# A change to a kernel

A Trainium2 kernel in raw Bass. Each change is traced through the code before it is run; then its result is given, and at the end why.

## The inputs

The reference program's inputs, by name, type and shape:

~~~text
L0_attn_x: float32 [4, 1024, 512]
L0_attn_wq: float32 [512, 512]
L0_attn_wk: float32 [512, 128]
L0_attn_wv: float32 [512, 128]
L0_attn_wo: float32 [512, 512]
L0_attn_gq: float32 [1, 4, 128]
L0_attn_gk: float32 [1, 128]
L0_ffn_gate_w: float32 [32, 512]
L0_ffn_bias: float32 [32]
L0_ffn_w_gate: float32 [32, 256, 512]
L0_ffn_w_up: float32 [32, 256, 512]
L0_ffn_w_down: float32 [32, 512, 256]
L0_ffn_sg: float32 [256, 512]
L0_ffn_su: float32 [256, 512]
L0_ffn_sd: float32 [512, 256]
~~~

## The kernel

This version passes the check below. Parts that the changes do not touch are left out, as marked.

~~~python
from contextlib import ExitStack
import numpy as np
import concourse.bass as bass
from concourse import mybir
F32 = mybir.dt.float32
F32R = mybir.dt.float32r
BF16 = mybir.dt.bfloat16
I32 = mybir.dt.int32
U32 = mybir.dt.uint32
ALU = mybir.AluOpType
ACT = mybir.ActivationFunctionType
AX = mybir.AxisListType
P = 128
B, SEQ, D = 4, 1024, 512
# ... lines 15 to 17 left out
E, TOPK, FF = 32, 6, 256
FB = FF // P
CAP = 192
HALF = CAP // 2
ROUTE_SCALE = 1.5
H, DH = 4, 128
GT = 4
G = NT // GT
GTOK = GT * P
PLACES = 6
XS = 6
SA, SB_ = 12, 16
ROW = D + E
DUMP = TOK
ROWS = TOK + HALF
# ... lines 33 to 44 left out
NORM_AT = (0, 1)
# ... lines 46 to 57 left out
LEAD = 6
WGU, WDN = KB * 2 * FF, FB * D
WALL = WGU + WDN
# ... lines 61 to 106 left out
    for name, shape in (("wqkv", [P, KB, 6 * DH]), ("wo", [P, H, D])):
        for part in ("hi", "lo"):
            tensor = nc.alloc_sbuf_tensor_at(f"{name}_{part}", shape, F32R, offset=at)
            at += 4 * shape[1] * shape[2]
            if name == "wqkv":
                k.wqkv_hi, k.wqkv_lo = (tensor, None) if part == "hi" else (k.wqkv_hi, tensor)
            else:
                k.wo_hi, k.wo_lo = (tensor, None) if part == "hi" else (k.wo_hi, tensor)
    return k
def piece(p):
    g, r = divmod(p, 6)
    kind = ("gate", "up", "down")[r % 3]
    there = g > 0 if kind == "down" else g < G
    return (kind, g - 1 if kind == "down" else g, r // 3) if there else (None, g, 0)
def place_of_group(g):
    return g % PLACES
def staged_buffers(nc, places, name, u, n):
    part = KB * GTOK * 4
    at = (nc.sbuf_base + 31) // 32 * 32
    places.enter_context(nc.sbuf_tensor(f"{name}{u}_{n}", [P, 2 * KB * GTOK], F32))
    hi = nc.alloc_sbuf_tensor_at(f"ht_hi{u}_{n}", [P, KB, GTOK], F32R, offset=at)
    lo = nc.alloc_sbuf_tensor_at(f"ht_lo{u}_{n}", [P, KB, GTOK], F32R, offset=at + part)
    return at, hi, lo
def front(nc, a, k, n, src, acc, accs, htab, slots, staged, raw, xs, w_loaded, y_stored):
    with ExitStack() as ctx:
        sb = lambda name, shape, dt: ctx.enter_context(nc.sbuf_tensor(f"{name}{n}", shape, dt))
        pb = lambda name: ctx.enter_context(nc.psum_tensor(f"{name}{n}", [P, 512], F32))
        sem = lambda name: own_semaphore(nc, k, f"{name}{n}")
        place = {PLACES - 2 + u: staged[u] for u in range(2)}
        for u in range(PLACES - 2):
            place[u] = staged_buffers(nc, ctx, "f_place", u, n)
        ht_hi = [place[u][1] for u in range(PLACES)]
        ht_lo = [place[u][2] for u in range(PLACES)]
        wide = [P, NT, E]
        full = 4 * NT * E
        work_at = (nc.sbuf_base + 31) // 32 * 32
        ctx.enter_context(nc.sbuf_tensor(f"f_work{n}", [P, 8 * NT * E], F32))
        in_work = lambda name, shape, dt, at: nc.alloc_sbuf_tensor_at(f"{name}{n}", shape, dt, offset=work_at + at)
        x = [in_work(f"d_x{u}_", [P, GT, D], F32, u * 2 * full) for u in range(2)]
        h = [in_work(f"d_h{u}_", [P, GT, D], F32, (2 + u) * 2 * full) for u in range(2)]
        t1, t2, t3, t4, t5, score = (in_work(f"r_{name}_", wide, F32, i * full)
                                     for i, name in enumerate(("t1", "t2", "t3", "t4", "t5", "score")))
        slot_a, slot_b, mask = (in_work(f"r_{name}_", wide, BF16, 6 * full + i * full // 2)
                                for i, name in enumerate(("slot_a", "slot_b", "mask")))
        def beside(name, shape, dt, u, at):
            return nc.alloc_sbuf_tensor_at(f"{name}{n}", shape, dt, offset=place[u][0] + at)
        stats = sb("d_stats", [P, GT, 6], F32)
        mv = [sb(f"d_mv{u}_", [P, GT, 2], F32) for u in range(2)]
        std = [sb(f"d_std{u}_", [P, GT], F32) for u in range(2)]
        rstd = [sb(f"d_rstd{u}_", [P, GT], F32) for u in range(2)]
# ... lines 157 to 201 left out
        stats_ready, std_ready, rstd_ready, h_ready = (sem(f"d_{name}_ready") for name in ("stats", "std", "rstd", "h"))
        t_ready, t_hi, t_lo = sem("d_t_ready"), sem("d_t_hi"), sem("d_t_lo")
# ... lines 204 to 213 left out
        tab_done, turned, grouped = sem("r_tab"), sem("r_turned"), sem("r_grouped")
        setup_shared, setup_hi, setup_lo = sem("setup_shared"), sem("setup_hi"), sem("setup_lo")
        router_set = 1 if n == 0 else 0
        if n == 0:
            setup_small, setup_zeroed, setup_dumps = sem("setup_small"), sem("setup_zeroed"), sem("setup_dumps")
        gu_hi = k.shared_hi[:, 0:WGU].rearrange("p (k c) -> p k c", k=KB)
        gu_lo = k.shared_lo[:, 0:WGU].rearrange("p (k c) -> p k c", k=KB)
        dn_hi = k.shared_hi[:, WGU:].rearrange("p (k c) -> p k c", k=FB)
        dn_lo = k.shared_lo[:, WGU:].rearrange("p (k c) -> p k c", k=FB)
        group = lambda ap, g: ap[g * GTOK:(g + 1) * GTOK, :].rearrange("(j p) d -> p j d", p=P)
        half = lambda ap, g, m: group(ap, g)[:, 2 * m:2 * m + 2, :]
        tile = lambda ap, i: ap[i * P:(i + 1) * P, :]
        flat = lambda t: t[:, :, :].rearrange("p t e -> p (t e)")
        by_expert = lambda t: flat(t).rearrange("p (e t) -> p e t", t=NT)
        per_token = lambda ap: ap.rearrange("p (t o) -> p t o", o=1).to_broadcast(wide)
        def at_spots(table, dense):
            count = [0]
            def spot():
                for p in range(6 * G + 6):
                    if table[p] == count[0] and piece(p)[0]:
                        dense(*piece(p))
                count[0] += 1
            return spot
        with nc.Block(no_gpsimd_drain=True) as block:
            @block.sync
            def _(sp):
                def load_x(g):
                    if g >= 2:
                        sp.wait_ge(h_ready, g - 1)
                    for m in range(2):
                        sp.dma_start(x[g % 2][:, 2 * m:2 * m + 2, :], half(src, g, m)).then_inc(x_loaded[g % 2][m], 16)
                def store_h(g):
                    sp.wait_ge(h_ready, g + 1)
                    sp.dma_start(group(htab, g)[:, :, 0:D], h[g % 2][:, :, :]).then_inc(h_stored[g % 2], 16)
                def load_xs(i):
                    if i >= XS:
                        sp.wait_ge(y_stored[i % XS], 16 * (i // XS))
                    sp.dma_start(xs[i % XS][:, :], tile(src, i)).then_inc(xs_loaded[i % XS], 16)
                def store_y(i):
                    sp.wait_ge(y_done, i + 1)
                    sp.dma_start(tile(acc, i), xs[i % XS][:, :]).then_inc(y_stored[i % XS], 16)
                    if 0 <= i - 1 and i - 1 + XS < NT:
                        load_xs(i - 1 + XS)
                def dense(kind, g, b):
                    if kind == "down":
                        store_y(4 * g + 2 * b)
                        store_y(4 * g + 2 * b + 1)
# ... lines 261 to 274 left out
                if n == 0:
                    sp.wait_ge(setup_zeroed, 1)
                    sp.dma_start(htab[DUMP:ROWS, :], zeros[:, :]).then_inc(setup_dumps, 16)
                    for one in accs:
# ... lines 279 to 292 left out
                for u in range(2):
                    sp.wait_ge(up_ready, FB * (PLACES - 2 + u) + FB)
                    for c in range(3):
                        part = slice(c * THIRD, (c + 1) * THIRD)
                        sp.dma_start(raw[u][:, part], a["w_experts"][u, :, part]).then_inc(w_loaded[u][c], 16)
                    spot()
                sp.wait_ge(w_done, 1)
                with nc.allow_non_contiguous_dma(reason="32 weights behind each row of tokens"):
                    sp.dma_start(htab[0:TOK, D:ROW].rearrange("(t p) e -> p t e", p=P), t1[:, :, :]).then_inc(w_stored, 16)
# ... lines 302 to 305 left out
                if n == 0:
                    sp.wait_ge(setup_dumps, 16 * (1 + len(accs)))
            @block.gpsimd
            def _(pool):
                def dense(kind, g, b):
                    if kind == "up":
# ... lines 312 to 316 left out
                        pool.tensor_tensor(in_lo[g % 2][:, b, :], inter[i % 2][:, :], in_hi[g % 2][:, b, :].bitcast(F32),
                                           ALU.subtract).then_inc(ilo_ready, 1)
# ... lines 319 to 328 left out
                pool.tensor_tensor(t1[:, :, :], score[:, :, :], mask[:, :, :], ALU.mult).then_inc(weighed, 1)
                spot()
                pool.wait_ge(inverted, 1)
                pool.tensor_tensor(t1[:, :, :], t1[:, :, :], per_token(per_tok[:, :]), ALU.mult).then_inc(w_done, 1)
                spot()
            @block.scalar
            def _(act):
                def root(g):
                    act.wait_ge(stats_ready, g + 1)
                    act.activation(std[g % 2][:, :], mv[g % 2][:, :, 1], ACT.Sqrt, bias=k.ln_eps[:, :]).then_inc(std_ready, 1)
                def normalise(g):
                    act.wait_ge(rstd_ready, g + 1)
                    if g >= 2:
                        act.wait_ge(h_stored[g % 2], 16 * (g // 2))
                        act.wait_ge(t_ready, 4 * (g - 2) + 4)
                    for j in range(GT):
                        got = act.activation(h[g % 2][:, j, :], x[g % 2][:, j, :], ACT.Identity,
                                             bias=shift[g % 2][:, j:j + 1], scale=rstd[g % 2][:, j:j + 1])
                    got.then_inc(h_ready, 1)
                def turn(g, c):
                    act.wait_ge(t_ready, 4 * g + c + 1)
# ... lines 350 to 353 left out
                    if n == 0 and g == PLACES - 2:
                        act.wait_ge(setup_dumps, 16 * (1 + len(accs)))
# ... lines 356 to 427 left out
            @block.vector
            def _(dve):
                def take_stats(g):
# ... lines 431 to 437 left out
                    for j in range(GT):
                        got = dve.bn_aggr(mv[g % 2][:, j, :], stats[:, j, :])
                    got.then_inc(stats_ready, 1)
                def invert(g):
                    dve.wait_ge(std_ready, g + 1)
                    if g >= 2:
                        dve.wait_ge(h_ready, g - 1)
                    dve.reciprocal(rstd[g % 2][:, :], std[g % 2][:, :])
                    dve.drain()
                    dve.scalar_tensor_tensor(shift[g % 2][:, :], mv[g % 2][:, :, 0], -1.0, rstd[g % 2][:, :],
                                             ALU.mult, ALU.mult).then_inc(rstd_ready, 1)
                def turn(g, c):
                    dve.wait_ge(t_hi, 4 * g + c + 1)
                    at = place_of_group(g)
                    dve.tensor_tensor(ht_lo[at][:, c, :], ps_t[c % 2][:, :], ht_hi[at][:, c, :].bitcast(F32),
                                      ALU.subtract).then_inc(t_lo, 1)
                def take_logits(g):
                    dve.wait_ge(lg_turned, g + 1)
                    dve.tensor_scalar(logits[:, g * GT:(g + 1) * GT, :],
                                      ps_fold[:, 0:GT * E].rearrange("p (j c) -> p j c", j=GT),
                                      1.0, None, ALU.mult).then_inc(lg_taken, 1)
                def dense(kind, g, b):
                    if kind == "up":
# ... lines 461 to 465 left out
                        dve.tensor_tensor(inter[i % 2][:, :], silu[i % 2][:, :], ps_up[:, :], ALU.mult).then_inc(mul_done, 1)
                    if kind == "down":
                        for i in (4 * g + 2 * b, 4 * g + 2 * b + 1):
                            dve.wait_ge(xs_loaded[i % XS], 16 * (i // XS) + 16)
                            dve.wait_ge(d_ready, i + 1)
                            dve.scalar_tensor_tensor(xs[i % XS][:, :], ps_down[i % 2][:, :], 0.5, xs[i % XS][:, :],
                                                     ALU.mult, ALU.add).then_inc(y_done, 1)
                spot = at_spots(DVE_AT, dense)
                if n == 0:
# ... lines 475 to 477 left out
                    dve.tensor_tensor(k.router[:, :, 1, :], raw_router[:, :, :], k.router[:, :, 0, :].bitcast(F32),
                                      ALU.subtract).then_inc(setup_lo, 1)
# ... lines 480 to 482 left out
                for g in range(G):
# ... lines 484 to 491 left out
                    if g == 0:
                        for i, part in enumerate((slice(0, WGU), slice(WGU, WALL))):
                            dve.wait_ge(setup_hi, router_set + 1 + i)
                            got = dve.tensor_tensor(k.shared_lo[:, part], raw_shared[:, part], k.shared_hi[:, part].bitcast(F32),
                                                    ALU.subtract)
# ... lines 497 to 505 left out
                dve.tensor_scalar(t5[:, :, :], t3[:, :, :], 1.0 / 3.0, -0.5, ALU.mult, ALU.add)
# ... lines 507 to 509 left out
                dve.tensor_tensor(t2[:, :, :], t5[:, :, :], t3[:, :, :], ALU.mult)
                dve.drain()
                dve.scalar_tensor_tensor(t5[:, :, :], t2[:, :, :], 1.0, t3[:, :, :], ALU.add, ALU.mult)
# ... lines 513 to 535 left out
                dve.tensor_tensor_scan(flat(t4), flat(seg), flat(t3), 0.0, ALU.mult, ALU.add)
# ... lines 537 to 541 left out
                dve.scalar_tensor_tensor(t4[:, :, :], t5[:, :, :], float(TOPK), t3[:, :, :], ALU.is_le, ALU.mult)
# ... lines 543 to 554 left out
                dve.tensor_tensor_scan(flat(up_to), flat(seg), flat(t2), 0.0, ALU.mult, ALU.add)
                spot()
                dve.drain()
                dve.tensor_tensor(t4[:, :, :], up_to[:, :, :], t2[:, :, :], ALU.subtract)
# ... lines 559 to 567 left out
                dve.scalar_tensor_tensor(t2[:, :, :], t5[:, :, :], float(CAP), mask[:, :, :], ALU.is_le, ALU.mult)
                spot()
                dve.drain()
                dve.scalar_tensor_tensor(t3[:, :, :], t5[:, :, :], -1.0 - NO_SLOT, t2[:, :, :], ALU.add, ALU.mult)
# ... lines 572 to 586 left out
                for t in range(NT):
# ... lines 588 to 597 left out
                    if t == WEIGH_AT:
# ... lines 599 to 603 left out
                        dve.tensor_scalar(per_tok[:, :], top8[:, :, 0:1].rearrange("p t o -> p (t o)"), ROUTE_SCALE * 0.5,
                                          None, ALU.mult).then_inc(inverted, 1)
                    spot()
                for i, (past, of) in enumerate(((t3, 0), (t4, HALF))):
                    dve.tensor_scalar(flat(past)[0:HALF, :], flat(up_to)[0:HALF, :], float(of), dump[:, :],
                                      ALU.subtract, ALU.is_le)
# ... lines 610 to 613 left out
                dve.tensor_scalar(row_of[:, :], tiles_of[:, :], float(NT), dump[:, :], ALU.is_ge, ALU.mult)
                dve.drain()
                dve.scalar_tensor_tensor(row_of[:, :], tiles_of[:, :], float(P), row_of[:, :], ALU.mult, ALU.add)
                dve.memset(slots[:, 2 * E:], 0)
                dve.wait_ge(tail_loaded, 16 * 3)
                dve.wait_ge(tabbed, NT)
                for g in range(E // EG):
                    dve.tensor_tensor(picked[:, g, :, :],
                                      ps_tab[0:SA * EG, g * EG * SB_:(g + 1) * EG * SB_].rearrange("p (s e) -> p s e", e=EG),
                                      diag[:, :, :], ALU.mult)
# ... lines 624 to 629 left out
                dve.tensor_tensor(by_group[:, :, :, :].rearrange("p g a e -> p g (a e)"),
# ... lines 631 to 633 left out
                                  ALU.mult).then_inc(grouped, 1)
# ... lines 635 to 637 left out
                dve.tensor_tensor(slots[:, 0:2 * E].rearrange("s (e h) -> s h e", h=2),
                                  in_halves(ps_cum[0][0:HALF, 0:2 * E]), in_halves(row_of[:, :]), ALU.add)
                spot()
            @block.tensor
            def _(pe):
                def turn(g, c):
                    pe.wait_ge(h_ready, g + 1)
# ... lines 645 to 649 left out
                    got.then_inc(t_ready, 1)
# ... lines 651 to 732 left out
                    pe.wait_ge(ida, t + 1)
                    if t == 0:
                        pe.matmul(ps_tab[0:SA * EG, :], no_slots[:, :], hot_b[0][:, :, :].rearrange("p s e -> p (s e)"),
                                  start=True, stop=False)
                    for g in range(GE):
                        got = pe.matmul(ps_tab[0:SA * EG, g * EG * SB_:(g + 1) * EG * SB_],
                                        part_a[u][:, g, :, :].rearrange("p s e -> p (s e)"),
                                        hot_b[u][:, :, g * EG:(g + 1) * EG],
                                        start=False, stop=t == NT - 1 and g == GE - 1)
                    got.then_inc(tabbed, 1)
                    spot()
                pe.wait_ge(tab_done, 1)
                pe.transpose(ps_tab[0:GE * SB_, 0:SA * EG], table[:, :, :].rearrange("r g b -> r (g b)"),
                             k.ident[0:SA * EG, 0:SA * EG]).then_inc(turned, 1)
                spot()
                pe.wait_ge(tail_loaded, 16 * 3)
                pe.wait_ge(grouped, 1)
                for at in range(SA // 2):
                    got = pe.matmul(ps_cum[0][0:HALF, 0:2 * E], to_slot[:, at, :],
                                    by_group[:, :, :, :].rearrange("p g (h a) e -> p h g a e", h=2)[:, :, :, at, :],
                                    start=at == 0, stop=at == SA // 2 - 1)
                got.then_inc(turned, 1)
                spot()
def routed_experts(nc, a, k, n, htab, acc, slots, raw, xs, w_loaded, y_stored):
    with ExitStack() as ctx:
        sb = lambda name, shape, dt: ctx.enter_context(nc.sbuf_tensor(f"{name}{n}", shape, dt))
        pb = lambda name: ctx.enter_context(nc.psum_tensor(f"{name}{n}", [P, 512], F32))
        sem = lambda name: own_semaphore(nc, k, f"{name}{n}")
        TC = 2 * CAP
        raw = raw + [sb("e_raw2_", [P, WALL], F32)]
        w_hi = [sb(f"e_w_hi{u}_", [P, WALL], F32R) for u in range(2)]
        w_lo = [sb(f"e_w_lo{u}_", [P, WALL], F32R) for u in range(2)]
        xg = [[sb(f"e_xg{r}{q}_", [HALF, ROW], F32) for q in range(2)] for r in range(GATHERED)]
        xt = [sb(f"e_xt{u}_", [P, KB, 2, CAP], F32R) for u in range(2)]
        gate_low, up_low = sb("e_gate_low", [P, FB, CAP], F32), sb("e_up_low", [P, FB, CAP], F32)
        gate_sum, up_sum = sb("e_gate_sum", [P, FB, CAP], F32), sb("e_up_sum", [P, FB, CAP], F32)
        silu = sb("e_silu", [P, TC], F32)
        inter = sb("e_inter", [P, TC], F32)
        in_hi = sb("e_in_hi", [P, TC], F32R)
        in_lo = sb("e_in_lo", [P, TC], F32R)
        y = [[sb(f"e_y{r}{q}_", [HALF, D], F32) for q in range(2)] for r in range(3)]
        ps_t = [pb(f"e_ps_t{i}_") for i in range(2)]
        ps_gate = ctx.enter_context(nc.psum_tensor(f"e_ps_gate{n}", [P, FB * 512], F32))
        ps_up = ctx.enter_context(nc.psum_tensor(f"e_ps_up{n}", [P, FB * 512], F32))
        ps_down = [pb(f"e_ps_down{q}_") for q in range(2)]
        gathered = [sem(f"e_gathered{r}_") for r in range(GATHERED)]
        added = sem("e_added")
        hi_ready, lo_ready = sem("e_hi_ready"), sem("e_lo_ready")
        t_ready, t_hi, t_lo = sem("e_t_ready"), sem("e_t_hi"), sem("e_t_lo")
        gate_ready, up_ready = sem("e_gate_ready"), sem("e_up_ready")
        gate_low_ready, up_low_ready = sem("e_gate_low_ready"), sem("e_up_low_ready")
        gate_sum_ready, up_sum_ready = sem("e_gate_sum_ready"), sem("e_up_sum_ready")
        silu_ready, mul_ready = sem("e_silu_ready"), sem("e_mul_ready")
        ihi_ready, ilo_ready = sem("e_ihi_ready"), sem("e_ilo_ready")
        d_ready, y_ready = sem("e_d_ready"), sem("e_y_ready")
        part = lambda t, c, m: t[:, 2 * c:2 * c + 2, m, :]
        third = lambda t, c: t[:, c * THIRD:(c + 1) * THIRD]
        high, low = (lambda bank, m=m: bank[:, :].rearrange("p (b o) -> p b o", b=FB)[:, :, m * CAP:(m + 1) * CAP]
                     for m in range(2))
        turned = lambda c: ps_t[c][:, 0:TC].rearrange("p (k s) -> p k s", k=2)
        attention_chunks = []
        if n == 0:
            att_loaded, att_hi, att_split = ([sem(f"e_att_loaded{u}_") for u in range(XS)], sem("e_att_hi"),
                                              sem("e_att_split"))
            cut = lambda ap, c: ap.rearrange("p k c -> p (k c)")[:, c * D:(c + 1) * D]
            attention_chunks = [tuple(cut(ap, c) for ap in (hi[:, :, :], lo[:, :, :], from_))
                                for hi, lo, from_, size in ((k.wqkv_hi, k.wqkv_lo, a["w_qkv"], WQKV),
                                                            (k.wo_hi, k.wo_lo, a["w_out"], H * D))
                                for c in range(size // D)]
        with nc.Block(no_gpsimd_drain=True) as block:
            @block.sync
            def _(sp):
                def load_weights(e, c):
                    sp.dma_start(third(raw[e % 3], c), third(a["w_experts"][e, :, :], c)).then_inc(w_loaded[e % 3][c], 16)
                def load_chunk(c):
                    sp.dma_start(xs[c % XS][:, :], attention_chunks[c][2]).then_inc(att_loaded[c % XS], 16)
                for c in range(3):
                    load_weights(2, c)
                for c in range(min(XS, len(attention_chunks))):
                    sp.wait_ge(y_stored[c], 16 * ((NT - 1 - c) // XS + 1))
                    load_chunk(c)
                for e in range(E - 3):
                    for c in range(3):
                        sp.wait_ge(lo_ready, 3 * e + c + 1)
                        load_weights(e + 3, c)
                    if XS <= e + XS - 2 < len(attention_chunks):
                        sp.wait_ge(att_split, e - 1)
                        load_chunk(e + XS - 2)
            @block.gpsimd
            def _(pool):
                def gather(e):
                    for q in range(2):
                        row = bass.IndirectOffsetOnAxis(ap=slots[:, 2 * e + q:2 * e + q + 1], axis=0)
                        pool.indirect_dma_start(xg[e % GATHERED][q][:, :], None, htab, row).then_inc(gathered[e % GATHERED], 16)
                def scatter(e):
                    if e:
                        pool.wait_ge(added, 32 * e)
                    for q in range(2):
                        row = bass.IndirectOffsetOnAxis(ap=slots[:, 2 * e + q:2 * e + q + 1], axis=0)
                        pool.indirect_dma_start(acc, row, y[e % 3][q][:, :], None, compute_op=ALU.add).then_inc(added, 16)
                for e in range(GATHERED):
                    gather(e)
                for u in range(XS):
                    pool.wait_ge(y_stored[u], 16 * ((NT - 1 - u) // XS + 1))
# ... lines 837 to 842 left out
            @block.scalar
            def _(act):
                def split(e, c):
                    act.wait_ge(w_loaded[e % 3][c], 16 * (e // 3) + 16)
                    act.activation(third(w_hi[e % 2], c), third(raw[e % 3], c), ACT.Copy).then_inc(hi_ready, 1)
                def turn(e):
                    for c in range(2):
                        act.wait_ge(t_ready, 2 * e + c + 1)
# ... lines 851 to 871 left out
                def split_chunk(c):
                    hi, lo, from_ = attention_chunks[c]
                    act.wait_ge(att_loaded[c % XS], 16 * (c // XS) + 16)
                    act.activation(hi, xs[c % XS][:, :], ACT.Copy).then_inc(att_hi, 1)
# ... lines 876 to 897 left out
            @block.vector
            def _(dve):
                def split(e, c):
                    dve.wait_ge(hi_ready, 3 * e + c + 1)
                    dve.tensor_tensor(third(w_lo[e % 2], c), third(raw[e % 3], c), third(w_hi[e % 2], c).bitcast(F32),
                                      ALU.subtract).then_inc(lo_ready, 1)
                def turn(e):
                    for c in range(2):
                        dve.wait_ge(t_hi, 2 * e + c + 1)
                        dve.tensor_tensor(part(xt[e % 2], c, 1), turned(c), part(xt[e % 2], c, 0).bitcast(F32),
                                          ALU.subtract).then_inc(t_lo, 1)
# ... lines 909 to 915 left out
                def gate(e):
                    dve.wait_ge(silu_ready, e + 1)
                    dve.tensor_tensor(inter[:, :], silu[:, :], up_sum[:, :, :].rearrange("p b s -> p (b s)"),
                                      ALU.mult).then_inc(mul_ready, 1)
                def split_inner(e):
                    dve.wait_ge(ihi_ready, e + 1)
                    dve.tensor_tensor(in_lo[:, :], inter[:, :], in_hi[:, :].bitcast(F32),
                                      ALU.subtract).then_inc(ilo_ready, 1)
                def split_chunk(c):
                    hi, lo, from_ = attention_chunks[c]
                    dve.wait_ge(att_hi, c + 1)
                    dve.tensor_tensor(lo, xs[c % XS][:, :], hi.bitcast(F32), ALU.subtract).then_inc(att_split, 1)
# ... lines 928 to 946 left out
            @block.tensor
            def _(pe):
                def turn(e):
                    pe.wait_ge(gathered[e % GATHERED], 32 * (e // GATHERED) + 32)
                    for c in range(2):
# ... lines 952 to 959 left out
                        got.then_inc(t_ready, 1)
# ... lines 961 to 999 left out
def attention(nc, a, k, src, dst):
    softmax_scale = DH ** -0.5
    HK = H + 1
# ... lines 1003 to 1005 left out
    with ExitStack() as ctx:
        sb = lambda name, shape, dt: ctx.enter_context(nc.sbuf_tensor(name, shape, dt))
        sem = lambda name: ctx.enter_context(nc.semaphore(name))
# ... lines 1009 to 1018 left out
        mv = [sb(f"q_mv{w}", [P, 2, 2], F32) for w in range(2)]
        std = [sb(f"q_std{w}", [P, 2], F32) for w in range(2)]
        rstd = [sb(f"q_rstd{w}", [P, 2], F32) for w in range(2)]
        ht = [[sb(f"q_ht{part}{u}", [P, KB, P], F32R) for u in range(2)] for part in range(2)]
        raw = [sb(f"q_raw{u}", [P, HK, DH], F32) for u in range(2)]
# ... lines 1024 to 1039 left out
        stats_ready, std_ready, rstd_ready = sem("a_stats"), sem("a_std_ready"), sem("a_rstd_ready")
        h_ready = sem("a_h_ready")
        t_ready, t_hi, t_lo = sem("a_t_ready"), sem("a_t_hi"), sem("a_t_lo")
# ... lines 1043 to 1054 left out
        y_stored = [sem(f"a_y_stored{u}") for u in range(2)]
# ... lines 1056 to 1064 left out
        STEPS = range(-LEAD, NTILES + 1)
        def due(T, m, at, u=0):
            C = T - T % 2 + LEAD + u - 2 * (at // 8)
            return C if at % 8 == T % 2 * H + m and a_tile(C) else None
# ... lines 1069 to 1072 left out
        for T in STEPS:
            for m in range(H):
                for c in quarter(T, m):
                    take_bank(("prob", T, c), (p_lo, first_block(T) + c + 1))
                for u in range(2):
                    if (C := due(T, m, QT_AT[u], u)) is not None:
                        take_bank(("q_turned", C), (qt_lo, C + 1))
                    if u == 0 and (C := due(T, m, KT_AT)) is not None:
# ... lines 1081 to 1083 left out
                for u in range(2):
                    if (C := due(T, m, TURN_AT[u], u)) is not None:
                        take_bank(("turned", C), (t_lo, C + 1))
                    if (C := due(T, m, KV_AT[u], u)) is not None:
                        take_bank(("kv", C), (v_lo, C + 1))
                    if (C := due(T, m, Q_AT[u], u)) is not None:
                        take_bank(("q", C), (raw_ready, C + 1))
        bank = lambda *name: ring[place[name] % 3]
        with nc.Block(no_gpsimd_drain=True) as block:
            @block.sync
            def _(sp):
                def load_x(T):
                    if T >= 2:
                        sp.wait_ge(h_ready, T - 1)
                    sp.dma_start(x[T % 2][:, :], src[T * P:(T + 1) * P, :]).then_inc(x_loaded[T % 2], 16)
                def load_res(T):
                    if T >= 2:
                        sp.wait_ge(y_stored[T % 2], 16 * (T // 2))
                    sp.dma_start(res[T % 2][:, :], src[T * P:(T + 1) * P, :]).then_inc(r_loaded[T % 2], 16)
                def store(T):
                    sp.wait_ge(y_done, T + 1)
                    sp.dma_start(dst[T * P:(T + 1) * P, :], res[T % 2][:, :]).then_inc(y_stored[T % 2], 16)
# ... lines 1106 to 1109 left out
                for T in range(2, LEAD + 2):
# ... lines 1111 to 1113 left out
                for T in range(NTILES):
                    if T % 2 == 0 and a_tile(T + LEAD + 2):
                        load_x(T + LEAD + 2)
                        load_x(T + LEAD + 3)
# ... lines 1118 to 1120 left out
                for u in range(2):
                    sp.wait_ge(y_stored[u], 16 * (NTILES // 2))
            @block.scalar
            def _(act):
                def roots(T):
                    w, o = (T + LEAD) // 2 % 2, (T + 2) // 2 % 2
# ... lines 1127 to 1130 left out
                    if a_tile(T + LEAD):
                        act.wait_ge(stats_ready, (T + LEAD) // 2 + 1)
                        act.activation(std[w][:, :], mv[w][:, :, 1], ACT.Sqrt, bias=k.ln_eps[:, :]).then_inc(std_ready, 1)
                def turn(T):
                    act.wait_ge(t_ready, T + 1)
                    act.activation(ht[0][T % 2][:, :, :].rearrange("p k t -> p (k t)"), bank("turned", T)[:, :],
                                   ACT.Copy).then_inc(t_hi, 1)
                def unload_kv(T):
# ... lines 1139 to 1141 left out
                    act.activation(raw[T % 2][:, H, :], bank("kv", T)[:, 0:DH], ACT.Copy)
                    act.activation(v[0][:, batch_slot(T), T % NQ, :], bank("kv", T)[:, DH:2 * DH], ACT.Copy).then_inc(v_hi, 1)
                def unload_q(T):
                    act.wait_ge(q_ready, T + 1)
                    act.activation(raw[T % 2][:, 0:H, :].rearrange("p m d -> p (m d)"), bank("q", T)[:, :],
                                   ACT.Copy).then_inc(raw_ready, 1)
                def square(T):
                    act.drain()
                    for m in range(HK):
                        got = act.activation(rot[T % 2][:, m, :], raw[T % 2][:, m, :], ACT.Square,
# ... lines 1152 to 1174 left out
                for T in STEPS:
                    if T % 2 == 0:
                        roots(T)
                    for m in range(H):
# ... lines 1179 to 1182 left out
                        for u in range(2):
                            if (C := due(T, m, QT_AT[u], u)) is not None:
                                turn_q(C)
                            if u == 0 and (C := due(T, m, KT_AT)) is not None:
                                turn_k(C)
                        if 0 <= T * H + m + EXP_AHEAD < NHEADS:
                            soften(T * H + m + EXP_AHEAD)
                        for u in range(2):
                            if (C := due(T, m, TURN_AT[u], u)) is not None:
                                turn(C)
                            if (C := due(T, m, KV_AT[u], u)) is not None:
                                unload_kv(C)
                            if (C := due(T, m, Q_AT[u], u)) is not None:
                                unload_q(C)
                            if (C := due(T, m, SQUARE_AT[u], u)) is not None:
                                square(C)
            @block.vector
            def _(dve):
                def take_stats(T):
                    dve.wait_ge(x_loaded[T % 2], 16 * (T // 2) + 16)
                    dve.bn_stats(stats[T % 2][:, :], x[T % 2][:, :])
                def add_stats(T):
                    w = T // 2 % 2
                    dve.drain()
                    dve.bn_aggr(mv[w][:, 0, :], stats[0][:, :])
                    dve.bn_aggr(mv[w][:, 1, :], stats[1][:, :]).then_inc(stats_ready, 1)
                def invert_std(T):
                    dve.wait_ge(std_ready, T // 2 + 1)
                    dve.reciprocal(rstd[T // 2 % 2][:, :], std[T // 2 % 2][:, :]).then_inc(rstd_ready, 1)
                def invert_rms(T):
                    w = T // 2 % 2
                    dve.wait_ge(rms_ready, T // 2 + 1)
                    dve.reciprocal(inv_rms[w][:, :, :], rms[w][:, :, :])
                    dve.drain()
                    dve.tensor_scalar(q_scale[:, T % QSLOTS:T % QSLOTS + 2, :], inv_rms[w][:, :, 0:H], softmax_scale, None,
                                      ALU.mult)
                def scale_k(T):
                    dve.drain()
                    dve.tensor_scalar(rot[T % 2][:, H, :], rot[T % 2][:, H, :], inv_rms[T // 2 % 2][:, T % 2, H:HK], None,
                                      ALU.mult).then_inc(rot_ready, 1)
                def add_rotated(T):
                    dve.wait_ge(sin_ready, T + 1)
                    dve.wait_ge(squared, T + 1)
                    dve.tensor_tensor(rot[T % 2][:, :, :], gained[:, :, :], by_sin[:, :, :], ALU.add).then_inc(rot_added, 1)
                def turn(T):
                    dve.wait_ge(t_hi, T + 1)
                    dve.tensor_tensor(ht[1][T % 2][:, :, :].rearrange("p k t -> p (k t)"), bank("turned", T)[:, :],
                                      ht[0][T % 2][:, :, :].rearrange("p k t -> p (k t)").bitcast(F32),
                                      ALU.subtract).then_inc(t_lo, 1)
                def unload_v(T):
                    dve.wait_ge(v_hi, T + 1)
                    dve.tensor_tensor(v[1][:, batch_slot(T), T % NQ, :], bank("kv", T)[:, DH:2 * DH],
                                      v[0][:, batch_slot(T), T % NQ, :].bitcast(F32), ALU.subtract).then_inc(v_lo, 1)
                def turn_q(T):
                    dve.wait_ge(qt_hi, T + 1)
                    dve.tensor_tensor(qt[1][:, T % QSLOTS, :, :], bank("q_turned", T)[:, :].rearrange("p (m t) -> p m t", m=H),
                                      qt[0][:, T % QSLOTS, :, :].bitcast(F32), ALU.subtract).then_inc(qt_lo, 1)
                def turn_k(T):
                    dve.wait_ge(kt_hi, T // 2 + 1)
                    cols = slice((T % NQ) * P, (T % NQ + 2) * P)
                    dve.tensor_tensor(kt_[1][:, batch_slot(T), cols], bank("k_turned", T)[:, 0:2 * P],
                                      kt_[0][:, batch_slot(T), cols].bitcast(F32), ALU.subtract).then_inc(kt_lo, 1)
                def maximum(i):
# ... lines 1246 to 1249 left out
                    dve.tensor_scalar(neg_max[:, u:u + 1], top[:, u:u + 1], q_scale[:, i // H % QSLOTS, i % H:i % H + 1],
                                      -1.0, ALU.mult, ALU.mult).then_inc(m_ready, 1)
# ... lines 1252 to 1255 left out
                def turn_prob(T, c):
                    g = first_block(T) + c
                    dve.wait_ge(p_hi, g + 1)
                    dve.tensor_tensor(pt[1][g % 3][:, :], bank("prob", T, c)[:, :], pt[0][g % 3][:, :].bitcast(F32),
                                      ALU.subtract).then_inc(p_lo, 1)
                def collect(T):
                    dve.wait_ge(o_hi, T + 1)
                    dve.tensor_tensor(ot[1][:, :], ps_o[:, :], ot[0][:, :].bitcast(F32), ALU.subtract).then_inc(o_lo, 1)
                def add_residual(T):
                    dve.wait_ge(r_loaded[T % 2], 16 * (T // 2) + 16)
                    dve.wait_ge(out_ready, T + 1)
                    dve.tensor_tensor(res[T % 2][:, :], bank("out", T)[:, :], res[T % 2][:, :], ALU.add).then_inc(y_done, 1)
                take_stats(0)
                take_stats(1)
                add_stats(0)
                for T in STEPS:
                    for m in range(H):
                        if m == 0 and a_tile(T - 1):
                            collect(T - 1)
                        if T % 2 == 0 and m == 0:
                            if a_tile(T + LEAD):
                                invert_std(T + LEAD)
                            if a_tile(T + 2):
                                invert_rms(T + 2)
                        if m == RES_AT and a_tile(T - 1):
                            add_residual(T - 1)
                        if 0 <= T * H + m + EXP_AHEAD < NHEADS:
                            maximum(T * H + m + EXP_AHEAD)
                        for c in quarter(T, m):
                            turn_prob(T, c)
                        if 0 <= T * H + m + EXP_AHEAD - 1 < NHEADS:
                            invert(T * H + m + EXP_AHEAD - 1)
                        for u in range(2):
                            if (C := due(T, m, ROT_AT[u], u)) is not None:
                                add_rotated(C)
                            if (C := due(T, m, SCALE_K_AT[u], u)) is not None:
                                scale_k(C)
                            if (C := due(T, m, QT_AT[u], u)) is not None:
                                turn_q(C)
                            if u == 0 and (C := due(T, m, KT_AT)) is not None:
                                turn_k(C)
                        for u in range(2):
                            if (C := due(T, m, TURN_AT[u], u)) is not None:
                                turn(C)
                            if (C := due(T, m, KV_AT[u], u)) is not None:
                                unload_v(C)
                            if (C := due(T, m, STATS_AT[u] - 8, u)) is not None:
                                take_stats(C)
                                if u == 1:
                                    add_stats(C - 1)
            @block.gpsimd
            def _(pool):
                def normalise_x(T):
                    if T % 2 == 0:
                        pool.wait_ge(rstd_ready, T // 2 + 1)
                    if T >= 2:
                        pool.wait_ge(t_ready, T - 1)
                    w = T // 2 % 2
                    pool.tensor_scalar(h[T % 2][:, :], x[T % 2][:, :], mv[w][:, T % 2, 0:1], rstd[w][:, T % 2:T % 2 + 1],
                                       ALU.subtract, ALU.mult).then_inc(h_ready, 1)
                def gain(T):
# ... lines 1317 to 1321 left out
                    pool.tensor_tensor(gained[:, :, :], raw[T % 2][:, :, :], gains[:, :, :], ALU.mult)
                def by_sines(T):
                    j = T % NQ
                    pool.drain()
                    for m in range(2):
                        one, other = slice(m * half, (m + 1) * half), slice((1 - m) * half, (2 - m) * half)
                        pool.tensor_tensor(by_sin[:, :, one], gained[:, :, other],
                                           sin[:, j:j + 1, one].to_broadcast([P, HK, half]), ALU.mult)
                def by_cosines(T):
                    j = T % NQ
                    pool.drain()
                    for m in range(2):
                        one = slice(m * half, (m + 1) * half)
                        got = pool.tensor_tensor(gained[:, :, one], gained[:, :, one],
                                                 cos[:, j:j + 1, :].to_broadcast([P, HK, half]), ALU.mult)
                    got.then_inc(sin_ready, 1)
                def normalise_prob(i):
                    u = i % RING
                    pool.wait_ge(inv_ready, i + 1)
                    pool.tensor_scalar(prob[:, u, 0:width(i)], prob[:, u, 0:width(i)], inv[:, u:u + 1],
                                       1.0, ALU.mult, ALU.mult).then_inc(p_ready, 1)
                for T in STEPS:
                    for m in range(H):
                        if 0 <= T * H + m + EXP_AHEAD - 1 < NHEADS:
                            normalise_prob(T * H + m + EXP_AHEAD - 1)
                        for u in range(2):
                            if (C := due(T, m, GAIN_AT[u], u)) is not None:
                                gain(C)
                            if (C := due(T, m, SIN_AT[u], u)) is not None:
                                by_sines(C)
                            if (C := due(T, m, COS_AT[u], u)) is not None:
                                by_cosines(C)
                            if (C := due(T, m, NORM_AT[u], u)) is not None:
                                normalise_x(C)
            @block.tensor
            def _(pe):
                def claim(*name):
                    n = place[name]
                    if n >= 3:
                        pe.wait_ge(*freed_by[n - 3])
                def turn(T):
                    claim("turned", T)
                    pe.wait_ge(h_ready, T + 1)
                    for c in range(KB):
                        got = pe.transpose(bank("turned", T)[:, c * P:(c + 1) * P], h[T % 2][:, c * P:(c + 1) * P], k.ident[:, :])
                    got.then_inc(t_ready, 1)
                def project(T, what, at, n, ready):
                    claim(what, T)
                    pe.wait_ge(t_lo, T + 1)
                    for c in range(KB):
                        got = split_products(pe, bank(what, T)[:, 0:n], (ht[0][T % 2][:, c, :], ht[1][T % 2][:, c, :]),
                                             (k.wqkv_hi[:, c, at:at + n], k.wqkv_lo[:, c, at:at + n]), c == 0, c == KB - 1)
                    got.then_inc(ready, 1)
                def turn_q(T):
                    claim("q_turned", T)
                    pe.wait_ge(rot_ready, T + 1)
# ... lines 1378 to 1430 left out
                for T in STEPS:
                    for m in range(H):
# ... lines 1433 to 1436 left out
                        for u in range(2):
                            if (C := due(T, m, QT_AT[u], u)) is not None:
                                turn_q(C)
                            if u == 0 and (C := due(T, m, KT_AT)) is not None:
# ... lines 1441 to 1444 left out
                            output(T - 1)
                        for u in range(2):
                            if (C := due(T, m, TURN_AT[u], u)) is not None:
                                turn(C)
                            if (C := due(T, m, KV_AT[u], u)) is not None:
                                project(C, "kv", H * DH, 2 * DH, kv_ready)
                            if (C := due(T, m, Q_AT[u], u)) is not None:
                                project(C, "q", 0, H * DH, q_ready)
                    if a_tile(T):
                        for c in range(max(keys(T) - VALUES_BEHIND, 0), keys(T)):
                            values(T, c)
def build_program(nc, a, out):
    with ExitStack() as ctx:
        k = allocate_kept(nc, ctx)
        htab = nc.dram_tensor("htab", [ROWS, ROW], F32).ap()
        x1 = nc.dram_tensor("x_after_ffn", [ROWS, D], F32).ap()
        x2 = nc.dram_tensor("x_after_attention", [TOK, D], F32).ap()
        def ffn(n, src, acc):
            with nc.sbuf_tensor(f"slots{n}", [HALF, 2 * E + 4], U32) as slots, ExitStack() as places:
                staged = [staged_buffers(nc, places, "place", PLACES - 2 + u, n) for u in range(2)]
                raw = [nc.alloc_sbuf_tensor_at(f"e_raw{u}_{n}", [P, WALL], F32, offset=staged[u][0]) for u in range(2)]
                xs = [places.enter_context(nc.sbuf_tensor(f"d_xs{u}_{n}", [P, D], F32)) for u in range(XS)]
                w_loaded = [[own_semaphore(nc, k, f"e_w_loaded{r}{c}_{n}") for c in range(3)] for r in range(3)]
                y_stored = [own_semaphore(nc, k, f"d_y_stored{u}_{n}") for u in range(XS)]
                front(nc, a, k, n, src, acc, (x1, out), htab, slots, staged, raw, xs, w_loaded, y_stored)
                routed_experts(nc, a, k, n, htab, acc, slots, raw, xs, w_loaded, y_stored)
        ffn(0, a["x"], x1)
        attention(nc, a, k, x1, x2)
        ffn(1, x2, out)
def constants():
    tok = np.arange(TOK).reshape(NT, P)
    part, col = np.arange(P)[:, None], np.arange(P)[None, :]
    seg = np.ones((P, NT, E), np.float32)
    seg[:, :, 0] = 0.0
    diag = np.zeros((SA, EG, SB_, EG), np.float32)
    for e in range(EG):
        diag[:, e, :, e] = 1.0
    to_slot = np.zeros((GE * SB_, SA // 2, HALF), np.float32)
    for a in range(SA // 2):
        to_slot[:, a, a * SB_:(a + 1) * SB_] = np.tile(np.eye(SB_), (GE, 1))
    dims = np.arange(DH // 2)
    ang = np.power(np.float32(2500.0), (-dims / (DH // 2)).astype(np.float32)).astype(np.float32)
    rad = np.arange(SEQ).astype(np.float32)[:, None] * ang[None, :]
    turn = lambda t: np.ascontiguousarray(t.astype(np.float32).reshape(NQ, P, DH // 2).transpose(1, 0, 2))
    return {
        "ident": np.eye(P, dtype=np.float32),
        "causal": np.where(col > part, np.float32(-1e30), np.float32(0)).astype(np.float32),
        "upto": (part <= col).astype(np.float32),
        "seg": seg,
        "iota_a": np.broadcast_to(np.arange(SA, dtype=np.float32)[:, None], (P, SA, E)).copy(),
# ... lines 1495 to 1535 left out
~~~

## The check

Each version is built for the chip and then run in the instruction-level simulator with its race detector on. The run must end, and the outputs must be finite and agree with the reference within bounds. A version can fail by a data race, a semaphore race, a deadlock, NaN or inf, wrong values, a read of memory that it has not written, or a refusal by the build. The simulator fills memory that was never written with NaN and refuses most reads of bytes that still belong to an earlier tile.

## Change 1, to the kernel above

~~~diff
--- before.py
+++ after.py
@@ -127,7 +127,7 @@
     hi = nc.alloc_sbuf_tensor_at(f"ht_hi{u}_{n}", [P, KB, GTOK], F32R, offset=at)
     lo = nc.alloc_sbuf_tensor_at(f"ht_lo{u}_{n}", [P, KB, GTOK], F32R, offset=at + part)
     return at, hi, lo
-def front(nc, a, k, n, src, acc, accs, htab, slots, staged, raw, xs, w_loaded, y_stored):
+def front(nc, block, a, k, n, src, acc, accs, htab, slots, staged, raw, xs, w_loaded, y_stored):
     with ExitStack() as ctx:
         sb = lambda name, shape, dt: ctx.enter_context(nc.sbuf_tensor(f"{name}{n}", shape, dt))
         pb = lambda name: ctx.enter_context(nc.psum_tensor(f"{name}{n}", [P, 512], F32))
@@ -234,7 +234,7 @@
                         dense(*piece(p))
                 count[0] += 1
             return spot
-        with nc.Block(no_gpsimd_drain=True) as block:
+        if True:
             @block.sync
             def _(sp):
                 def load_x(g):
@@ -753,7 +753,7 @@
                                     start=at == 0, stop=at == SA // 2 - 1)
                 got.then_inc(turned, 1)
                 spot()
-def routed_experts(nc, a, k, n, htab, acc, slots, raw, xs, w_loaded, y_stored):
+def routed_experts(nc, block, a, k, n, htab, acc, slots, raw, xs, w_loaded, y_stored):
     with ExitStack() as ctx:
         sb = lambda name, shape, dt: ctx.enter_context(nc.sbuf_tensor(f"{name}{n}", shape, dt))
         pb = lambda name: ctx.enter_context(nc.psum_tensor(f"{name}{n}", [P, 512], F32))
@@ -799,7 +799,7 @@
                                 for hi, lo, from_, size in ((k.wqkv_hi, k.wqkv_lo, a["w_qkv"], WQKV),
                                                             (k.wo_hi, k.wo_lo, a["w_out"], H * D))
                                 for c in range(size // D)]
-        with nc.Block(no_gpsimd_drain=True) as block:
+        if True:
             @block.sync
             def _(sp):
                 def load_weights(e, c):
@@ -1466,8 +1466,9 @@
                 xs = [places.enter_context(nc.sbuf_tensor(f"d_xs{u}_{n}", [P, D], F32)) for u in range(XS)]
                 w_loaded = [[own_semaphore(nc, k, f"e_w_loaded{r}{c}_{n}") for c in range(3)] for r in range(3)]
                 y_stored = [own_semaphore(nc, k, f"d_y_stored{u}_{n}") for u in range(XS)]
-                front(nc, a, k, n, src, acc, (x1, out), htab, slots, staged, raw, xs, w_loaded, y_stored)
-                routed_experts(nc, a, k, n, htab, acc, slots, raw, xs, w_loaded, y_stored)
+                with nc.Block(no_gpsimd_drain=True) as block:
+                  front(nc, block, a, k, n, src, acc, (x1, out), htab, slots, staged, raw, xs, w_loaded, y_stored)
+                  routed_experts(nc, block, a, k, n, htab, acc, slots, raw, xs, w_loaded, y_stored)
         ffn(0, a["x"], x1)
         attention(nc, a, k, x1, x2)
         ffn(1, x2, out)
~~~

### Trace

1. The diff, hunk by hunk.
 - `front` takes `block` as a parameter. No buffer, index or shape changes.
 - In `front`, `with nc.Block(no_gpsimd_drain=True) as block:` becomes `if True:`. The five engine streams no longer end in a block of their own.
 - `routed_experts` takes `block`.
 - In `routed_experts`, the second `nc.Block` also becomes `if True:`.
 - `ffn` opens one `nc.Block` around both calls. No semaphore, wait, bank or tensor is added.

2. What the removed block end carried. Before, all streams of `front` left one block before any stream of `routed_experts` entered the next. Now each engine runs on from its last `front` instruction into its first routed instruction. The Trainium skill states that the engines are independent, each with its own instruction stream, and synchronise only through semaphores. So any order between engines across the seam must come from semaphore waits in the routed streams or in the `front` streams, printed or left out.

3. Does the builder accept two `@block.sync` functions in one block? The pages and code do not settle it, and nothing printed forbids it. The two-space indent under the `with` is legal Python. The call arguments match the new signatures in order: `nc, block, a, k, n, ...`. This place gives no finding.

4. Do tensor lifetimes change? `front` still has its own `with ExitStack() as ctx`, which closes when `front` returns. `routed_experts` then allocates from the same SBUF base, after `slots`, the two `staged` places and the six `xs`. Relative to that base, `front` starts with four places of 2 * KB * GTOK * 4 bytes. With KB = 4 and GTOK = 512 that is 16384 bytes each, so they fill 0 to 65536. Then comes `f_work`, 8 * NT * E * 4 = 8 * 32 * 32 * 4 = 32768 bytes, 65536 to 98304, with `t1` at 65536 to 69632. A possible 32-byte rounding moves this little.

5. The routed layout from the same base. WALL = 4 * 2 * 256 + 2 * 512 = 3072 floats, 12288 bytes.
 - `e_raw2_`: 0 to 12288, over place 0.
 - `w_hi`: two tensors, 12288 to 36864, over places 0, 1 and 2.
 - `w_lo`: two tensors, 36864 to 61440, over places 2 and 3.
 - `xg`: rows of ROW = 544 floats, 2176 bytes. `xg[0][0]` is 61440 to 63616 and `xg[0][1]` is 63616 to 65792.
 So `xg[0][1]` covers the first 256 bytes of `t1` on 96 partitions. These overlaps were harmless while the block end stood between the uses.

6. The `slots` handoff, traced. Writer: `dve.tensor_tensor(slots[:, 0:2 * E]...`, near the end of `front`'s DVE stream, followed only by `spot()`. It has no printed `then_inc`. Before it the DVE waits `tabbed, NT` = 32, multiplies into `picked`, and increments `grouped`; the PE then forms `ps_cum[0]` and increments `turned`. Reader: `gather(e)` on the pool, through `ap=slots[:, 2 * e + q:2 * e + q + 1]`.

7. Is the reader held? The pool's `front` stream ends with `pool.wait_ge(inverted, 1)`, the `tensor_tensor` that increments `w_done`, and `spot()`. The routed pool stream opens with `for e in range(GATHERED): gather(e)`. The first trip, e = 0, q = 0, reads column 0 of `slots`; q = 1 reads column 1. Neither has a wait in front of it. `inverted` comes from the DVE inside `for t in range(NT)` at `t == WEIGH_AT`, so it precedes `wait_ge(tabbed, NT)` and the slots write. Could the last `spot()` hold the pool long enough? It only runs `dense` for "up" pieces; its waits are partly left out, but those pieces concern FFN products, not the slots write. The reader is not ordered after the writer. In ffn 0 these columns have not been written yet if the pool gets there first.

8. The later `pool.wait_ge(y_stored[u], ...)` stands after the gathers. It protects the scatters into `acc`, and the middle and last experts, but comes too late for the first GATHERED gathers. `y_stored` comes from the dense residual path.

9. `xg` against `t1`. After `w_done`, SP issues `sp.dma_start(htab[0:TOK, D:ROW]..., t1[:, :, :])`, reading 65536 to 69632. After the same point the pool issues the gather into `xg[0][1]`, writing 63616 to 65792. No pool wait on `w_stored` is printed between them. The two DMAs are unordered: the DMA page of the Trainium skill says that only a completion semaphore orders DMAs. The same gather reads the columns D:ROW of `htab` that this store writes, a further pair on DRAM.

10. `raw[2]` against place 0. Routed SP opens with `load_weights(2, c)` for c = 0, 1, 2, with no wait, writing 0 to 12288. SP's `front` tail waits `w_done`; lines 302 to 305 are left out, and for n = 0 it waits `setup_dumps`. Group 6 sits in place 6 % 6 = 0, and `beside` lays routing tensors over places. Which ones lies in left-out lines, so the exact partner is not named here. No printed line shows the routing tail finished.

11. `w_hi` on ACT. `split(0, c)` waits `w_loaded[0][c]` at 16, met by loads issued inside `front` before its `wait_ge(w_done, 1)`. Any ACT `front` tail is hidden. The printed wait shows that raw data landed, not that places 0 and 1 are free.

12. PSUM. Routed `ps_t` and the other banks replace `front`'s banks. The PE's first turn waits `gathered` at 32, which no longer implies that the DVE has finished reading `ps_cum[0]`. This is another possible pair.

13. The semaphores keep their names and counts. `w_loaded` and `y_stored` are shared as before, and `e_*` names are made through `own_semaphore`, so counts do not restart. No wait gains a second kind of increment.

14. Weighing. The unordered slots read, the `t1`/`xg` overlap and the gather against the `htab` store are present on every schedule, since no semaphore orders them. Reading unwritten `slots`, with nonsense row numbers, is the rival first symptom, because the gather likely issues before the DVE's tail. All are consequences of the lost barrier. The forecast is a data race reported by the detector, with an unwritten read as the nearest alternative.

Verdict before the run: it fails with a data race (chance of passing: 4 in 100).

### Result

The version read memory that it had not written, or went out of bounds.

~~~text
RuntimeError: Attempt to read data for sbuf tensor slots0 (id: 21) accessed memory that's uninitialized
~~~

## Why change 1 failed

Another version passed the same check. Against the failing version (the hunks that bear on the fault; 3 others are left out):

~~~diff
--- before.py
+++ after.py
@@ -127,7 +127,7 @@
     hi = nc.alloc_sbuf_tensor_at(f"ht_hi{u}_{n}", [P, KB, GTOK], F32R, offset=at)
     lo = nc.alloc_sbuf_tensor_at(f"ht_lo{u}_{n}", [P, KB, GTOK], F32R, offset=at + part)
     return at, hi, lo
-def front(nc, block, a, k, n, src, acc, accs, htab, slots, staged, raw, xs, w_loaded, y_stored):
+def front(nc, a, k, n, src, acc, accs, htab, slots, staged, raw, xs, w_loaded, y_stored):
     with ExitStack() as ctx:
         sb = lambda name, shape, dt: ctx.enter_context(nc.sbuf_tensor(f"{name}{n}", shape, dt))
         pb = lambda name: ctx.enter_context(nc.psum_tensor(f"{name}{n}", [P, 512], F32))
@@ -234,7 +234,7 @@
                         dense(*piece(p))
                 count[0] += 1
             return spot
-        if True:
+        with nc.Block(no_gpsimd_drain=True) as block:
             @block.sync
             def _(sp):
                 def load_x(g):
@@ -753,7 +753,7 @@
                                     start=at == 0, stop=at == SA // 2 - 1)
                 got.then_inc(turned, 1)
                 spot()
-def routed_experts(nc, block, a, k, n, htab, acc, slots, raw, xs, w_loaded, y_stored):
+def routed_experts(nc, a, k, n, htab, acc, slots, raw, xs, w_loaded, y_stored):
     with ExitStack() as ctx:
         sb = lambda name, shape, dt: ctx.enter_context(nc.sbuf_tensor(f"{name}{n}", shape, dt))
         pb = lambda name: ctx.enter_context(nc.psum_tensor(f"{name}{n}", [P, 512], F32))
@@ -799,7 +799,7 @@
                                 for hi, lo, from_, size in ((k.wqkv_hi, k.wqkv_lo, a["w_qkv"], WQKV),
                                                             (k.wo_hi, k.wo_lo, a["w_out"], H * D))
                                 for c in range(size // D)]
-        if True:
+        with nc.Block(no_gpsimd_drain=True) as block:
             @block.sync
             def _(sp):
                 def load_weights(e, c):
@@ -1466,9 +1475,8 @@
                 xs = [places.enter_context(nc.sbuf_tensor(f"d_xs{u}_{n}", [P, D], F32)) for u in range(XS)]
                 w_loaded = [[own_semaphore(nc, k, f"e_w_loaded{r}{c}_{n}") for c in range(3)] for r in range(3)]
                 y_stored = [own_semaphore(nc, k, f"d_y_stored{u}_{n}") for u in range(XS)]
-                with nc.Block(no_gpsimd_drain=True) as block:
-                  front(nc, block, a, k, n, src, acc, (x1, out), htab, slots, staged, raw, xs, w_loaded, y_stored)
-                  routed_experts(nc, block, a, k, n, htab, acc, slots, raw, xs, w_loaded, y_stored)
+                front(nc, a, k, n, src, acc, (x1, out), htab, slots, staged, raw, xs, w_loaded, y_stored)
+                routed_experts(nc, a, k, n, htab, acc, slots, raw, xs, w_loaded, y_stored)
         ffn(0, a["x"], x1)
         attention(nc, a, k, x1, x2)
         ffn(1, x2, out)
~~~

The fault is the join of `front` and `routed_experts` in one block. In the pool's stream, `wait_ge(inverted, 1)`, the multiply that increments `w_done` and one `spot()` are now followed directly by `gather(0)`. Its first indirect DMA takes row numbers from `slots[:, 0:1]`, with no wait before it. Columns 0 to 63 are written by the last printed DVE instruction of `front`, `dve.tensor_tensor(slots[:, 0:2 * E]...`.

`inverted` is incremented inside `for t in range(NT)`. The slots write still needs the rest of that loop, `tabbed` at NT, the multiply into `picked`, `tab_done`, `turned`, `grouped` and the PE's `ps_cum[0]` product. The earlier `memset(slots[:, 2 * E:], 0)` touches only the four tail columns. The gather therefore reads bytes never written, and the message names `slots0`. It names no column or instruction; q = 0 of `gather(0)` is likely.

The rule comes from the message and the code. The repair restores the two `with nc.Block` lines and the calls without `block`, so `front` ends before routing begins. That is a cure. The block end's meeting of engines is inferred from the two results. A chip would be harmed: the Trainium skill's architecture page says engines synchronise only through semaphores, so the gather could use stale row numbers (not run).

The trace in hindsight. Step 14 went wrong: "The forecast is a data race reported by the detector, with an unwritten read as the nearest alternative." Steps 6 and 7 had found the `slots` read, but the order in which the accesses meet was never followed. The printed pool stream shows it. The index read of `gather(0)`, q = 0, comes before that gather's `htab` data reads and before q = 1 writes `xg[0][1]` over `t1`. The racing `slots` write comes at the DVE's end, so of these accesses the read fails first; the pool stream alone does not rank it against SP's and ACT's first routed accesses. "Present on every schedule" did not rank the faults.

Step 13's "counts do not restart" rests on `own_semaphore`, whose body is not printed; it should have stayed open. Step 2 took the block end's barrier as given. Step 8's claim that the `y_stored` wait protects "the middle and last experts" rests on left-out lines, their gathers among them.

The sums of steps 4 and 5 recount correctly, with KB = 4 and NT = 32 taken from values not printed. The `t1`/`xg`, `htab` and `raw[2]` pairs are not run.

To carry over. When two blocks are joined, list the first access of each engine's second stream, check that its bytes are already written, and walk those accesses in issue order. An index read by an indirect DMA comes before the data races that the same DMA would cause.
